# A change to a kernel

A Trainium2 kernel in raw Bass. Each change is traced through the code before it is run; then its result is given, and at the end why.

## The inputs

From the reference program:

~~~python
kernel_name = 'mk_adaln_d1_jaxref_r8_7c7725'
~~~

The reference program's inputs, by name, type and shape:

~~~text
L0_attn_x: float32 [8, 256, 256]
L0_attn_W_qkv: float32 [8192, 256]
L0_attn_W_z: float32 [4096, 256]
L0_attn_W_b: float32 [32, 256]
L0_attn_W_a: float32 [32, 256]
L0_attn_conv_w: float32 [8192, 1, 4]
L0_attn_dt_bias: float32 [32]
L0_attn_A_log: float32 [32]
L0_attn_norm_w: float32 [128]
L0_attn_W_out: float32 [256, 4096]
L0_ffn_gate_w: float32 [16, 256]
L0_ffn_W1: float32 [16, 176, 256]
L0_ffn_W2: float32 [16, 256, 176]
L0_ffn_W3: float32 [16, 176, 256]
L0_ffn_Ws1: float32 [352, 256]
L0_ffn_Ws2: float32 [256, 352]
L0_ffn_Ws3: float32 [352, 256]
L0_c: float32 [8, 256]
L0_wmod: float32 [256, 1536]
~~~

## The kernel

This version passes the check below. Parts that the changes do not touch are left out, as marked.

~~~python
import concourse.bass as bass
from concourse import mybir
from contextlib import ExitStack
HID, HEADS, DK, DV, VPH, TAPS = 256, 16, 128, 128, 2, 4
NV = HEADS * VPH
SEQS, T, P = 8, 256, 128
TOKENS = SEQS * T
TILES = TOKENS // P
PAIRS = 4
UNITS = PAIRS * HEADS
KH = HID // P
EXPERTS, INNER, SHARED = 16, 176, 352
# ... lines 13 to 16 left out
LEVELS = [2, 4, 8, 16, 32, 64]
LN_EPS, RMS_EPS = 1e-5, 1e-6
# ... lines 19 to 31 stand in the diff
def load_phase(nc, k, ins):
    ALU, ACT, fp32 = k.ALU, k.ACT, k.fp32
    with ExitStack() as ctx:
        def sb(name, shape):
            return ctx.enter_context(nc.sbuf_tensor(name, shape, fp32))
# ... lines 37 to 41 left out
        ps = ctx.enter_context(nc.psum_tensor("ps_mod", [P, 512], fp32))
# ... lines 43 to 49 stand in the diff
        @block.sync
        def _(sp):
            sp.dma_start(cT[:], ins["cT"]).then_inc(c_in, 16)
            sp.dma_start(wmod[:], ins["wmod"]).then_inc(wmod_in, 16)
            for dst, src in consts:
                sp.dma_start(dst[:], src).then_inc(const_in, 16)
            sp.wait_ge(const_in, 16 * len(consts))
            sp.wait_ge(x_in, 16)
        @block.scalar
        def _(act):
            act.dma_start(k.x[:], ins["x"]).then_inc(x_in, 16)
# ... lines 61 to 63 left out
        def _(pe):
# ... lines 65 to 72 left out
        def _(dve):
# ... lines 74 to 88 left out
def gate_phase(nc, k, m):
    ALU, ACT, fp32 = k.ALU, k.ACT, k.fp32
    with ExitStack() as ctx:
# ... lines 92 to 97 left out
        def _(dve):
# ... lines 99 to 116 left out
        def sb(nm, shape):
            return ctx.enter_context(nc.sbuf_tensor(f"{name}_{nm}", shape, fp32))
        def sem(nm):
            return ctx.enter_context(nc.semaphore(f"{name}_{nm}"))
# ... lines 121 to 187 left out
def decay_phase(nc, k):
    ALU, ACT, fp32, bf16 = k.ALU, k.ACT, k.fp32, k.bf16
    with ExitStack() as ctx:
        def sb(nm, shape, dt=fp32):
            return ctx.enter_context(nc.sbuf_tensor(nm, shape, dt))
# ... lines 193 to 196 left out
        before = sb("before", [NV, TOKENS])
        first = sb("first", [NV, TOKENS])
# ... lines 199 to 219 left out
        def _(act):
# ... lines 221 to 232 left out
        def _(dve):
# ... lines 234 to 256 left out
def split_in_three(dve, ALU, step, n, parts, middle, value, rows):
    for i, ins in enumerate((
# ... lines 259 to 262 left out
        ins().then_inc(step, 1)
        dve.wait_ge(step, n + i + 1)
def copy_split_parts(act, ACT, step, n, parts, middle, low, rows):
    act.wait_ge(step, n + 4)
# ... lines 267 to 273 stand in the diff
            return ctx.enter_context(nc.sbuf_tensor(nm, shape, dt))
        def two(nm, shape, dt=fp32):
            return [sb(f"{nm}{s}", shape, dt) for s in (0, 1)]
        def sem(nm):
            return ctx.enter_context(nc.semaphore(nm))
        W = two("W", [P, WCOLS + 16])
        WO = two("WO", [P, 2, HID])
        rawk = sb("rawk", [P, 2, T])
        rawv = [sb(f"rawv{v}", [P, 2, T]) for v in (0, 1)]
# ... lines 283 to 285 left out
        KQ = two("KQ", [P, 2, 2 * T])
        Ktok = two("Ktok", [P, 4, P])
        V = two("V", [P, 2, 2, 2, P])
        silz = two("silz", [P, 2, 2 * T])
        tw = two("tw", [P, 3, 4, 2])
        diagb = sb("diagb", [P, 2, 4, P])
# ... lines 292 to 300 stand in the diff
        R = sb("R", [P, 4, P])
# ... lines 302 to 312 left out
        def bank(step):
            return ps[:, place[STEP[step][0]], :]
        filled = {b: sem(f"filled_{b}") for b in BANK_ORDER}
        emptied = {b: sem(f"emptied_{b}") for b in BANK_ORDER}
        w_loaded = [sem("w_loaded0"), sem("w_loaded1")]
        wo_loaded = [sem("wo_loaded0"), sem("wo_loaded1")]
# ... lines 319 to 329 stand in the diff
        def wait_filled(eng, step, n):
            eng.wait_ge(filled[STEP[step][0]], count(step, n, 1))
        def wait_emptied(eng, step, n):
            eng.wait_ge(emptied[STEP[step][0]], count(step, n, 2))
        def wait_free(eng, step, n):
            eng.wait_ge(emptied[STEP[step][0]], count(step, n, 1))
        def fills(ins, step):
            ins.then_inc(filled[STEP[step][0]], 1)
        def empties(ins, step):
            ins.then_inc(emptied[STEP[step][0]], 1)
# ... lines 340 to 342 left out
        def half(t, b, g, second):
            return t.rearrange("p q (j two b) -> p q j two b", two=2, b=b)[:, 4 * g:4 * g + 4, :, second, :]
        def columns(t, b):
            return t.rearrange("p (q j b) -> p q j b", q=4, b=b)
# ... lines 347 to 353 left out
        def _(sp):
            def load(n, s):
                head = wh_in[n % HEADS] if isinstance(n, int) else \
                    wh_in[ds(n % HEADS, 1)].rearrange("a p n -> (a p) n")
                sp.dma_start(W[s][:], head).then_inc(w_loaded[s], 16)
# ... lines 359 to 365 left out
            with sp.Fori(1, UNITS // 2) as i:
                for s in (0, 1):
                    wait_filled(sp, "z1", 2 * i + (s - 2))
                    load(2 * i + s, s)
                    sp.wait_ge(projected, 2 * i + s)
                    load_wo(2 * i + s, s)
            wait_filled(sp, "z1", UNITS - 2)
            load(UNITS, 0)
            sp.wait_ge(w_loaded[0], 16 * (UNITS // 2 + 1))
            sp.wait_ge(w_loaded[1], 16 * (UNITS // 2))
            for s in (0, 1):
# ... lines 377 to 394 stand in the diff
                wait_free(pe, step, n)
# ... lines 396 to 407 left out
            def gram(c, n, s):
                step = f"gram{c}"
                if c == 0:
                    wait_emptied(pe, "Kback", n)
                wait_free(pe, step, n)
                for b in range(2):
                    j = 2 * b + c
                    last = pe.matmul(bank(step)[:, 256 * b:256 * b + 256], KQ[s][:, 0, j * P:(j + 1) * P],
                                     KQ[s][:, :, j * P:(j + 1) * P], start=True, stop=True)
                fills(last, step)
# ... lines 418 to 423 stand in the diff
                    turn("Kback", lambda j: Ktok[s][:, j, :], n, "Kt")
                elif part in ("V0t", "V1t"):
                    v = int(part[1])
                    turn(part, lambda j: rawv[v][:, j // 2, (j % 2) * P:(j % 2 + 1) * P], n, f"v{v}")
                elif part in ("dec0", "dec1"):
# ... lines 429 to 493 stand in the diff
                    for b in range(2):
                        last = pe.matmul(bank(step)[:, 256 * b:256 * b + 256],
# ... lines 496 to 511 stand in the diff
                    step = f"Ot{v}"
# ... lines 513 to 521 left out
                for v in (0, 1):
                    for j in range(4):
                        last = pe.matmul(yacc[:, j // 2, j % 2, :], gated[:, v, j * P:(j + 1) * P],
                                         WO[s][:, v, :],
# ... lines 526 to 547 stand in the diff
                for j in range(4):
                    last = act.activation(rawk[:, j // 2, (j % 2) * P:(j % 2 + 1) * P], bank("Kt")[:, j * P:(j + 1) * P], ACT.Square,
                                          accum_out=ksum[:, j:j + 1])
                last.then_inc(k_squared, 1)
            def key_back(n, s):
                wait_filled(act, "Kback", n)
                empties(act.activation(KQ[s][:, 0, :], bank("Kback"), ACT.Copy), "Kback")
            def values(v, n, s):
                step = f"V{v}t"
                wait_filled(act, step, n)
                empties(act.activation(V[s][:, :, :, v, :].rearrange("p c b n -> p b c n"),
                                       bank(step).rearrange("p (b c n) -> p b c n", b=2, c=2), ACT.Copy), step)
# ... lines 560 to 571 stand in the diff
                    last = act.activation(gated[:, q // 4, (q % 4) * P:(q % 4 + 1) * P], O[:, q, :], ACT.Square, accum_out=osum[:, q:q + 1])
                last.then_inc(o_squared, 1)
            def output_mean(u):
                act.wait_ge(o_squared, 2 * u + 2)
                act.activation(omean[:], osum[:], ACT.Copy, bias=RMS_EPS, scale=1.0 / DV).then_inc(o_meaned, 1)
            def unit(u, s):
# ... lines 578 to 626 stand in the diff
        def _(pool):
            def token_weights(n, s):
                wait_parity_free(pool, n)
                if isinstance(n, int):
                    src = k.tokw[:, 0:4, :].rearrange("p t (c h) -> p c t h", c=3)[:, :, :, 0:2]
                    pool.tensor_copy(tw[s][:], src).then_inc(tw_ready, 1)
# ... lines 633 to 639 left out
                if not isinstance(n, int):
                    wait_emptied(pool, "dec1", n - 1)
                pool.tensor_tensor(diagb[:], k.ident[:].unsqueeze(1).unsqueeze(1).broadcast_to([P, 2, 4, P]),
                                   tw[s][:, 2].rearrange("p t v -> p v t").unsqueeze(3).broadcast_to([P, 2, 4, P]),
                                   ALU.mult).then_inc(diag_ready, 1)
# ... lines 645 to 659 stand in the diff
                pool.tensor_tensor(oscale[:], omean[:], k.half[:], ALU.pow).then_inc(o_scaled, 1)
                pool.wait_ge(o_scaled, u + 1)
                for c in (0, 1):
                    pool.tensor_tensor(On[:, 4 * c:4 * c + 4, :], O[:, 4 * c:4 * c + 4, :],
                                       oscale[:, 4 * c:4 * c + 4].unsqueeze(2).broadcast_to([P, 4, P]),
                                       ALU.mult).then_inc(o_normed, 1)
            def unit(u, s):
# ... lines 667 to 700 stand in the diff
            def normalise_keys(n, s):
                dve.wait_ge(k_scaled, n + 1)
                empties(dve.tensor_tensor(Ktok[s][:], bank("Kt").rearrange("p (j n) -> p j n", j=4),
                                          kscale[:].unsqueeze(2).broadcast_to([P, 4, P]), ALU.mult), "Kt")
# ... lines 705 to 712 left out
            def key_products(c, n, s):
                step = f"gram{c}"
                if c == 0:
                    wait_emptied(dve, "dec0", n)
                    wait_emptied(dve, "dec1", n)
                    if not isinstance(n, int):
                        dve.wait_ge(u_ready, 2 * n)
                wait_filled(dve, step, n)
                src = bank(step).rearrange("p (b a t) -> p b a t", b=2, a=2)
                e = E[s][:, :, :, c, :].rearrange("p v b t -> p b v t")
                dve.tensor_tensor(Araw[:, c, :, :, 1:P],
                                  src[:, :, 0, 1:P].unsqueeze(2).broadcast_to([P, 2, 2, P - 1]),
                                  e[:, :, :, 0:P - 1], ALU.mult).then_inc(a_ready, 1)
                empties(dve.tensor_tensor(PT[s][:, c], src[:, :, 1, :].unsqueeze(2).broadcast_to([P, 2, 2, P]),
                                          e, ALU.mult), step)
            def level(b, g, u):
                step = f"T{b}_{g}"
                wait_filled(dve, step, u)
# ... lines 731 to 756 stand in the diff
                    b, v = q // 2, q % 2
                    last = dve.scalar_tensor_tensor(R[:, q, :], bank("KS")[:, q * P:(q + 1) * P],
                                                    tw[s][:, 0, 2 * b + 1, v:v + 1], V[s][:, 1, b, v, :],
                                                    ALU.mult, ALU.add)
# ... lines 761 to 771 stand in the diff
                                                     ALU.mult, ALU.mult), f"Ot{v}")
            for b in BANK_ORDER:
                dve.sem_inc(emptied[b], 1)
            for b in LEVELS:
# ... lines 776 to 786 stand in the diff
            key_products(1, 0, 0)
# ... lines 788 to 801 left out
def route_phase(nc, k):
# ... lines 803 to 805 left out
    with ExitStack() as ctx:
        def sb(nm, shape, dt=fp32):
            return ctx.enter_context(nc.sbuf_tensor(nm, shape, dt))
# ... lines 809 to 822 left out
        logits_done, exp_done, step, comb_done, turned, cleared, split_step = (
            ctx.enter_context(nc.semaphore(n)) for n in
            ("logits_done", "exp_done", "route_step", "comb_done", "route_turned", "csplit_cleared", "csplit_step"))
        block = ctx.enter_context(nc.Block())
        @block.tensor
        def _(pe):
# ... lines 829 to 838 left out
        def _(act):
            act.wait_ge(logits_done, 1)
            act.activation(score[:].rearrange("p t g e -> p (t g e)"), ps[:, 7, 0:TILES * EXPERTS], ACT.Exp,
                           scale=-1.0).then_inc(exp_done, 1)
            copy_split_parts(act, ACT, split_step, 1, k.csplit, middle, rows, EXPERTS)
        @block.vector
        def _(dve):
# ... lines 846 to 880 left out
            dve.tensor_tensor(comb[:], comb[:], total[:].unsqueeze(2).broadcast_to([P, TILES, EXPERTS]),
                              ALU.mult).then_inc(comb_done, 1)
# ... lines 883 to 890 left out
def experts_phase(nc, k, fw_in, fwt_in, w2t_in, esel_in, out):
    ALU, ACT, fp32 = k.ALU, k.ACT, k.fp32
# ... lines 893 to 904 stand in the diff
        silu = [sb(f"silu{s}", [P, 512]) for s in (0, 1)]
        inner = [sb(f"inner{s}", [P, 512]) for s in (0, 1)]
# ... lines 907 to 913 stand in the diff
        esel_loaded = sem("esel_loaded")
        block = ctx.enter_context(nc.Block())
        @block.sync
        def _(sp):
# ... lines 918 to 947 stand in the diff
                    pe.wait_ge(inner_ready, STEPS * p + m)
# ... lines 949 to 962 stand in the diff
                if isinstance(m, int) and m == 0 or not isinstance(m, int):
# ... lines 964 to 986 stand in the diff
# ... lines 987 to 995 left out
            act.wait_ge(stored, 16 * PAIRS)
        @block.vector
        def _(dve):
# ... lines 999 to 1018 left out
            with dve.Fori(0, PAIRS) as p:
# ... lines 1020 to 1033 left out
                dve.tensor_tensor(xs, xs, fadd[:].rearrange("p b c n -> p (b c) n"), ALU.add).then_inc(x_step, 1)
                dve.wait_ge(x_step, 3 * p + 3)
def adaln_layer(nc, ins, out):
    with ExitStack() as ctx:
# ... lines 1038 to 1052 stand in the diff
        k.dtb = sb("dtb", [NV, 1])
# ... lines 1054 to 1057 left out
        k.half = sb("half", [P, 8])
# ... lines 1059 to 1070 left out
def kernel(**inputs):
# ... lines 1072 to 1076 left out
    def halves(w):
        return w.T.reshape(KH, P, w.shape[0]).transpose(1, 0, 2)
    def columns(*parts):
        return np.concatenate(parts, axis=-1)
# ... lines 1081 to 1086 left out
    taps = np.concatenate([conv[HEADS * DK:2 * HEADS * DK].reshape(HEADS, 1, DK, TAPS),
# ... lines 1088 to 1101 left out
    m1 = np.where(i[:, None] == i, 1, np.where((i[:, None] // 2 == i // 2) & (i[:, None] < i), -1, 0))
    mlev = np.stack([np.where(i[:, None] == first_cols(b), 1,
# ... lines 1104 to 1106 left out
    dsel = r[:, None] % 32 == np.arange(NV)
# ... lines 1108 to 1112 left out
    arrays = {
# ... lines 1114 to 1116 left out
        "nw": a["L0_attn_norm_w"].reshape(DV, 1),
# ... lines 1118 to 1124 stand in the diff
    nc = bacc.Bacc("TRN2", target_bir_lowering=False, num_devices=1)
    ins, feed = {}, {}
    for name, value in arrays.items():
        value = np.ascontiguousarray(value)
        feed[f"in_{name}"] = value
        ins[name] = nc.dram_tensor(f"in_{name}", value.shape, mybir.dt.from_np(value.dtype),
# ... lines 1131 to 1135 left out
~~~

## The check

Each version is built for the chip and then run in the instruction-level simulator with its race detector on. The run must end, and the outputs must be finite and agree with the reference within bounds. A version can fail by a data race, a semaphore race, a deadlock, NaN or inf, wrong values, a read of memory that it has not written, or a refusal by the build. The simulator fills memory that was never written with NaN and refuses most reads of bytes that still belong to an earlier tile. The race detector takes semaphore waits and drains, with what follows from them, as order. Queue order serves between TensorE's matmuls and transposes, except in the row-tile case below; on another engine it does not order a compute instruction's write after an earlier compute instruction's read, whatever the distance. It also counts as data races, when nothing orders them, two engines on one PSUM bank and 32-partition quadrant, reads included; two matmuls from different row tiles of one tiling mode into one bank and quadrant; and two Pool instructions in which different Q7 cores both read or both write the same 16 partitions, the cores being counted from each operand's start partition. A wait on an engine's compute instruction covers its earlier compute instructions. Most reads of SBUF or PSUM bytes last written under another tensor's name are refused, padding included.

## Change 1, to the kernel above

~~~diff
--- before.py
+++ after.py
@@ -19,13 +19,14 @@
 WCOLS = KH * 6 * P
 SPLITS = 3
 BANK_ORDER = {
-    "A0": ["k", "v0", "v1", "V0t", "dec0", "gram0", "z0"],
-    "A1": ["q", "Kt", "Kback", "V1t", "dec1", "gram1", "z1"],
-    "P0": ["Xt0"] + [f"T{b}_0" for b in LEVELS] + ["Y0", "Y1", "Ot1"],
-    "P1": ["Xt1"] + [f"T{b}_1" for b in LEVELS] + ["S", "PY0"],
-    "P2": [f"XZ{b}_0" for b in LEVELS] + ["KS", "PY1"],
-    "P3": [f"XZ{b}_1" for b in LEVELS] + ["QS", "Ot0"],
+    "A0": ["k", "Kt", "v0", "V0t", "dec0", "gram0"],
+    "A1": ["q", "v1", "Kback", "V1t", "dec1", "gram1"],
+    "T0": [f"T{b}_0" for b in LEVELS] + ["Y0_0", "Y1_0", "Y2_0", "Y0_1", "Y1_1", "Y2_1"],
+    "T1": ["z0", "z1"] + [f"T{b}_1" for b in LEVELS],
+    "P0": ["Xt0"] + [f"XZ{b}_0" for b in LEVELS] + ["res1_0", "res2_0", "KS", "res1_1", "res2_1", "Ot1"],
+    "P1": ["Xt1"] + [f"XZ{b}_1" for b in LEVELS] + ["S", "QS", "PY0", "PY1", "Ot0"],
 }
+CONVOLVED = ["k", "q", "v1", "v0"]
 STEP = {s: (bank, i) for bank, steps in BANK_ORDER.items() for i, s in enumerate(steps)}
 class Kept:
     pass
@@ -43,7 +44,7 @@
         c_in, wmod_in, const_in, x_in, c_silu, mod_ready, step = (
             ctx.enter_context(nc.semaphore(n)) for n in
             ("c_in", "wmod_in", "const_in", "x_in", "c_silu", "mod_ready", "mod_step"))
-        consts = [(k.ident, ins["ident"]), (k.m1, ins["m1"]), (k.mlev, ins["mlev"]), (k.dsel, ins["dsel"]),
+        consts = [(k.ident, ins["ident"]), (k.ident16, ins["ident16"]), (k.m1, ins["m1"]), (k.mlev, ins["mlev"]), (k.dsel, ins["dsel"]),
                   (k.nw, ins["nw"]), (k.wab, ins["wab"]), (k.dtb, ins["dtb"]),
                   (k.alog, ins["alog"]), (k.gate, ins["gate"]), (k.low, ins["low"]), (k.low4, ins["low4"])]
         block = ctx.enter_context(nc.Block())
@@ -267,7 +268,7 @@
     act.activation(parts[32:32 + rows, :], middle[:], ACT.Copy)
     act.activation(parts[64:64 + rows, :], low[:], ACT.Copy)
 def attention_phase(nc, k, wh_in, wo_in):
-    ALU, ACT, fp32 = k.ALU, k.ACT, k.fp32
+    ALU, ACT, fp32, fp16, bf16 = k.ALU, k.ACT, k.fp32, k.fp16, k.bf16
     ds = bass.ds
     with ExitStack() as ctx:
         def sb(nm, shape, dt=fp32):
@@ -292,9 +293,12 @@
         E = two("E", [P, 2, 2, 2, P])
         Araw = sb("Araw", [P, 2, 2, 2, P])
         U = two("U", [P, 8, P])
+        U16 = sb("U16", [P, 8, P], fp16)
         PT = two("PT", [P, 2, 2, 2, P])
-        XZ = sb("XZ", [P, 2, 8, P])
-        N = {b: sb(f"N{b}", [P, 8, P]) for b in LEVELS}
+        XZ = two("XZ", [P, 2, 8, P], fp16)
+        N = {b: sb(f"N{b}", [P, 8, P], fp16) for b in LEVELS}
+        VB = two("VB", [P, 2, 2, P], bf16)
+        RB = sb("RB", [P, 4, P], bf16)
         Y = sb("Y", [P, 8, P])
         EY = sb("EY", [P, 2, 2, P])
         S = sb("S", [P, 2, 2 * DV])
@@ -319,11 +323,12 @@
         tap_last, taps = sem("tap_last"), sem("taps")
         k_squared, k_floored, k_scaled = sem("k_squared"), sem("k_floored"), sem("k_scaled")
         tw_ready, diag_ready = sem("tw_ready"), sem("diag_ready")
-        a_ready, u_ready, z_ready = sem("a_ready"), sem("u_ready"), sem("z_ready")
-        y0_copied, dqs_ready = sem("y0_copied"), sem("dqs_ready")
+        a_ready, u16_ready, u_ready, z_ready = sem("a_ready"), sem("u16_ready"), sem("u_ready"), sem("z_ready")
+        vb_ready, ey_ready, rb_ready = sem("vb_ready"), sem("ey_ready"), sem("rb_ready")
         o_squared, o_meaned, o_scaled, o_normed = (sem("o_squared"), sem("o_meaned"), sem("o_scaled"), sem("o_normed"))
         y_zeroed, projected, x_step = sem("y_zeroed"), sem("unit_projected"), sem("x_step")
         preset = sem("preset")
+        TAPS_OF = {"k": 0, "q": 1, "v0": 2, "v1": 3}
         def count(step, n, more):
             b, i = STEP[step]
             return n * len(BANK_ORDER[b]) + (i + more)
@@ -377,18 +382,19 @@
                 sp.wait_ge(wo_loaded[s], 16 * (UNITS // 2))
         @block.tensor
         def _(pe):
-            def project(step, n, s):
+            def project(step, n, s, halves=(0, 1)):
                 col = ["k", "q", "v0", "v1", "z0", "z1"].index(step)
                 if col == 0:
-                    loads = n // 2 + 1
-                    pe.wait_ge(w_loaded[s], 16 * loads)
+                    pe.wait_ge(w_loaded[s], 16 * (n // 2 + 1))
                 pair = (n // HEADS) % PAIRS
-                wait_free(pe, step, n)
-                for h in range(KH):
+                if 0 in halves:
+                    wait_free(pe, step, n)
+                for h in halves:
                     last = pe.matmul(bank(step), W[s][:, (h * 6 + col) * P:(h * 6 + col + 1) * P],
                                      k.hT[:, h, pair * 512:(pair + 1) * 512] if isinstance(n, int) else
                                      k.hT[:, h, ds(pair * 512, 512)], start=(h == 0), stop=(h == KH - 1))
-                fills(last, step)
+                if KH - 1 in halves:
+                    fills(last, step)
             def turn(step, source, n, ready):
                 if STEP[ready][0] != STEP[step][0]:
                     wait_emptied(pe, ready, n)
@@ -418,6 +424,8 @@
             def prepare(part, n, s):
                 if part in ("k", "q", "v0", "v1", "z0", "z1"):
                     project(part, n, s)
+                elif part[0] == "z":
+                    project(part[:2], n, s, (0,) if part.endswith("first") else (1,))
                 elif part == "Kt":
                     turn("Kt", lambda j: rawk[:, j // 2, (j % 2) * P:(j % 2 + 1) * P], n, "k")
                 elif part == "Kback":
@@ -429,65 +437,88 @@
                     spread_decay(int(part[3]), n)
                 else:
                     gram(int(part[4]), n, s)
-            def start_inverse(g, u):
-                step = f"Xt{g}"
+            def start_inverse(g, u, s):
                 pe.wait_ge(z_ready, 2 * u + (g + 1))
-                wait_free(pe, step, u)
-                for q in range(4):
-                    last = pe.transpose(bank(step)[:, q * P:(q + 1) * P], XZ[:, 1, 4 * g + q, :], k.ident[:])
-                fills(last, step)
+                four(f"Xt{g}", u, lambda q: XZ[s][:, 1, 4 * g + q, :], lambda q: k.ident16[:])
             def level(b, g, u, s, before):
                 step = f"T{b}_{g}"
                 wait_emptied(pe, before, u)
                 wait_free(pe, step, u)
                 for q in range(4):
-                    last = pe.matmul(columns(bank(step)[:, 0:256], b)[:, q], U[s][:, 4 * g + q, :],
-                                     half(XZ[:, 0], b, g, 0)[:, q], start=True, stop=True)
+                    last = pe.matmul(columns(bank(step)[:, 0:256], b)[:, q], U16[:, 4 * g + q, :],
+                                     half(XZ[s][:, 0], b, g, 0)[:, q], start=True, stop=True)
                 fills(last, step)
-            def update(b, g, u):
+            def update(b, g, u, s):
                 step = f"XZ{b}_{g}"
                 wait_emptied(pe, f"T{b}_{g}", u)
                 wait_free(pe, step, u)
                 if b != LEVELS[-1]:
                     for q in range(4):
-                        pe.matmul(columns(bank(step)[:, 0:256], b)[:, q], XZ[:, 1, 4 * g + q, :],
+                        pe.matmul(columns(bank(step)[:, 0:256], b)[:, q], XZ[s][:, 1, 4 * g + q, :],
                                   half(N[b][:], b, g, 0)[:, q], start=True, stop=True)
                 for q in range(4):
                     last = pe.matmul(columns(bank(step)[:, 256:512], b)[:, q], N[b][:, 4 * g + q, :],
-                                     half(XZ[:, 1], b, g, 1)[:, q], start=True, stop=True)
+                                     half(XZ[s][:, 1], b, g, 1)[:, q], start=True, stop=True)
                 fills(last, step)
             def four(step, u, left, right):
                 wait_free(pe, step, u)
                 for q in range(4):
                     last = pe.matmul(bank(step)[:, q * P:(q + 1) * P], left(q), right(q), start=True, stop=True)
                 fills(last, step)
+            def solve(i, c, u, s, right):
+                step = f"Y{i}_{c}"
+                wait_free(pe, step, u)
+                for q in range(4):
+                    last = pe.matmul(bank(step)[:, q * P:(q + 1) * P], XZ[s][:, 1, 4 * c + q, :], right(q),
+                                     start=(i == 0 and q == 0), stop=True, skip_group_check=True)
+                fills(last, step)
+            def residual(i, c, u, s):
+                wait_emptied(pe, f"Y{i - 1}_{c}", u)
+                four(f"res{i}_{c}", u, lambda q: U[s][:, 4 * c + q, :], lambda q: Y[:, 4 * c + q, :])
+            def refine(i, c, u, s):
+                wait_emptied(pe, f"res{i}_{c}", u)
+                solve(i, c, u, s, lambda q: RB[:, q, :])
             def unit(u, s):
                 n, t = u + 1, 1 - s
-                start_inverse(0, u)
-                start_inverse(1, u)
-                prepare("k", n, t)
-                between = {2: ["q"], 4: ["v0", "Kt"], 8: ["v1"], 16: [], 32: ["Kback", "V0t"], 64: []}
+                def also(*parts):
+                    for part in parts:
+                        prepare(part, n, t)
+                start_inverse(0, u, s)
+                start_inverse(1, u, s)
+                also("k")
+                beside = {2: ["q"], 4: ["Kt"], 8: [], 16: ["v1"], 32: ["v0"], 64: []}
                 before = ["Xt0", "Xt1"]
-                pe.wait_ge(u_ready, 2 * u + 2)
                 for b in LEVELS:
+                    if b == 16:
+                        also(*beside[b])
                     for g in (0, 1):
                         level(b, g, u, s, before[g])
+                    if b != 16:
+                        also(*beside[b])
                     for g in (0, 1):
-                        update(b, g, u)
+                        update(b, g, u, s)
                     before = [f"XZ{b}_0", f"XZ{b}_1"]
-                    for part in between[b]:
-                        prepare(part, n, t)
+                also("V0t")
                 wait_emptied(pe, before[0], u)
-                wait_emptied(pe, "V1t", u)
-                four("Y0", u, lambda q: XZ[:, 1, q, :], lambda q: V[s][:, 0, q // 2, q % 2, :])
-                prepare("V1t", n, t)
-                wait_emptied(pe, "Y0", u)
+                wait_emptied(pe, before[1], u)
+                pe.wait_ge(vb_ready, u + 1)
+                solve(0, 0, u, s, lambda q: VB[s][:, q // 2, q % 2, :])
+                also("Kback", "z0 first")
+                pe.wait_ge(u_ready, 2 * u + 2)
+                residual(1, 0, u, s)
+                also("z0 second")
+                refine(1, 0, u, s)
+                also("dec0", "V1t")
+                residual(2, 0, u, s)
+                refine(2, 0, u, s)
+                also("z1 first")
+                pe.wait_ge(ey_ready, u + 1)
                 wait_free(pe, "S", u)
                 for b in range(2):
                     last = pe.matmul(bank("S")[:, 256 * b:256 * b + 256], Ktok[s][:, 2 * b, :],
                                      EY[:, b, :, :].rearrange("p v n -> p (v n)"), start=True, stop=True)
                 fills(last, "S")
-                prepare("dec0", n, t)
+                also("dec1")
                 wait_emptied(pe, "S", u)
                 for step, kq in (("KS", 0), ("QS", 1)):
                     wait_free(pe, step, u)
@@ -496,16 +527,19 @@
                                          KQ[s][:, kq, (2 * b + 1) * P:(2 * b + 2) * P], S[:, b, :],
                                          start=True, stop=True)
                     fills(last, step)
-                prepare("dec1", n, t)
+                also("z1 second")
+                wait_emptied(pe, "Y2_0", u)
                 four("PY0", u, lambda q: PT[s][:, 0, q // 2, q % 2, :], lambda q: Y[:, q, :])
-                wait_emptied(pe, "KS", u)
-                wait_emptied(pe, before[1], u)
-                four("Y1", u, lambda q: XZ[:, 1, 4 + q, :], lambda q: R[:, q, :])
-                prepare("gram0", n, t)
-                wait_emptied(pe, "Y1", u)
+                pe.wait_ge(rb_ready, u + 1)
+                solve(0, 1, u, s, lambda q: RB[:, q, :])
+                also("gram0")
+                residual(1, 1, u, s)
+                refine(1, 1, u, s)
+                also("gram1")
+                residual(2, 1, u, s)
+                refine(2, 1, u, s)
+                wait_emptied(pe, "Y2_1", u)
                 four("PY1", u, lambda q: PT[s][:, 1, q // 2, q % 2, :], lambda q: Y[:, 4 + q, :])
-                for part in ("gram1", "z0", "z1"):
-                    prepare(part, n, t)
                 for c in (0, 1):
                     pe.wait_ge(o_normed, 2 * u + (c + 1))
                 for v in (0, 1):
@@ -526,22 +560,24 @@
                                          start=False, stop=True, skip_group_check=True)
                 last.then_inc(projected, 1)
             pe.sem_inc(projected, 1)
-            for part in ("k", "q", "v0", "Kt", "v1", "Kback", "V0t", "V1t", "dec0", "dec1",
-                         "gram0", "gram1", "z0", "z1"):
+            for part in ("k", "q", "Kt", "v1", "v0", "V0t", "Kback", "z0", "dec0", "V1t", "dec1", "z1",
+                         "gram0", "gram1"):
                 prepare(part, 0, 0)
             units(pe, unit)
         @block.scalar
         def _(act):
             def last_tap(g, n, s):
-                step = ("k", "q", "v0", "v1")[g]
-                out = (rawk[:].rearrange("p b t -> p (b t)"), KQ[s][:, 1, :],
-                       rawv[0][:].rearrange("p b t -> p (b t)"), rawv[1][:].rearrange("p b t -> p (b t)"))[g]
+                step = CONVOLVED[g]
+                out = {"k": rawk[:].rearrange("p b t -> p (b t)"), "q": KQ[s][:, 1, :],
+                       "v0": rawv[0][:].rearrange("p b t -> p (b t)"),
+                       "v1": rawv[1][:].rearrange("p b t -> p (b t)")}[step]
+                tap = WCOLS + TAPS * TAPS_OF[step] + TAPS - 1
                 if g == 0:
                     wait_parity_free(act, n)
                     if not isinstance(n, int):
                         act.wait_ge(k_squared, n)
                 wait_filled(act, step, n)
-                act.activation(out, bank(step), ACT.Copy, scale=W[s][:, WCOLS + 4 * g + 3:WCOLS + 4 * g + 4]) \
+                act.activation(out, bank(step), ACT.Copy, scale=W[s][:, tap:tap + 1]) \
                    .then_inc(tap_last, 1)
             def key_squares(n):
                 wait_filled(act, "Kt", n)
@@ -560,12 +596,23 @@
             def silu_z(v, n, s):
                 wait_filled(act, f"z{v}", n)
                 empties(act.activation(silz[s][:, v, :], bank(f"z{v}"), ACT.Silu), f"z{v}")
-            def take_inverse(b, g, u):
+            def round_values(s):
+                act.activation(VB[s][:], V[s][:, 0], ACT.Copy).then_inc(vb_ready, 1)
+            def take_inverse(b, g, u, s):
                 step = f"XZ{b}_{g}"
                 wait_filled(act, step, u)
-                if b != LEVELS[-1]:
-                    act.activation(half(XZ[:, 0], b, g, 0), columns(bank(step)[:, 0:256], b), ACT.Copy)
-                empties(act.activation(half(XZ[:, 1], b, g, 1), columns(bank(step)[:, 256:512], b), ACT.Copy), step)
+                if b == LEVELS[-1]:
+                    ins = act.activation(half(XZ[s][:, 1], b, g, 1), columns(bank(step)[:, 256:512], b), ACT.Copy)
+                else:
+                    x = XZ[s][:, 0, 4 * g, :]
+                    both = bass.AP(tensor=x.tensor, offset=x.offset,
+                                   ap=[[2 * 8 * P, P], [8 * P + b, 2], [2 * b, 256 // b], [1, b]])
+                    ins = act.activation(both, bank(step).rearrange("p (w j b) -> p w j b", w=2, b=b), ACT.Copy)
+                empties(ins, step)
+            def take_y(i, c, u):
+                step = f"Y{i}_{c}"
+                wait_filled(act, step, u)
+                return act.activation(Y[:, 4 * c:4 * c + 4, :].rearrange("p q n -> p (q n)"), bank(step), ACT.Copy)
             def output_squares(c, u):
                 wait_emptied(act, f"PY{c}", u)
                 for q in range(4 * c, 4 * c + 4):
@@ -578,49 +625,58 @@
                 n, t = u + 1, 1 - s
                 for g in (0, 1):
                     wait_filled(act, f"Xt{g}", u)
-                    empties(act.activation(XZ[:, 0, 4 * g:4 * g + 4, :].rearrange("p q n -> p (q n)"),
+                    empties(act.activation(XZ[s][:, 0, 4 * g:4 * g + 4, :].rearrange("p q n -> p (q n)"),
                                            bank(f"Xt{g}"), ACT.Copy), f"Xt{g}")
                 last_tap(0, n, t)
                 for b in LEVELS:
+                    if b == 4:
+                        last_tap(1, n, t)
                     for g in (0, 1):
-                        take_inverse(b, g, u)
-                    if b == 2:
-                        last_tap(1, n, t)
-                    elif b == 4:
-                        last_tap(2, n, t)
+                        take_inverse(b, g, u, s)
+                    if b == 4:
                         key_squares(n)
                     elif b == 8:
+                        last_tap(2, n, t)
+                    elif b == 32:
                         last_tap(3, n, t)
-                    elif b == 32:
-                        key_back(n, t)
-                        values(0, n, t)
-                wait_filled(act, "Y0", u)
-                act.activation(Y[:, 0:4, :].rearrange("p q n -> p (q n)"), bank("Y0"), ACT.Copy).then_inc(y0_copied, 1)
+                empties(take_y(0, 0, u), "Y0_0")
+                values(0, n, t)
+                empties(take_y(1, 0, u), "Y1_0")
+                key_back(n, t)
+                silu_z(0, n, t)
                 values(1, n, t)
+                act.wait_ge(ey_ready, u + 1)
+                empties(take_y(2, 0, u), "Y2_0")
                 wait_filled(act, "S", u)
                 empties(act.activation(S[:].rearrange("p b n -> p (b n)"), bank("S"), ACT.Copy), "S")
+                wait_emptied(act, "V1t", n)
+                round_values(t)
+                wait_emptied(act, "KS", u)
+                act.activation(RB[:], R[:], ACT.Copy).then_inc(rb_ready, 1)
                 wait_filled(act, "QS", u)
                 for q in range(4):
                     last = act.activation(DQS[:, q, :], bank("QS")[:, q * P:(q + 1) * P], ACT.Copy,
                                           scale=tw[s][:, 1, 2 * (q // 2) + 1, q % 2:q % 2 + 1])
                 empties(last, "QS")
+                empties(take_y(0, 1, u), "Y0_1")
                 wait_filled(act, "PY0", u)
                 empties(act.activation(O[:, 0:4, :].rearrange("p q n -> p (q n)"), bank("PY0"), ACT.Copy), "PY0")
-                wait_filled(act, "Y1", u)
-                empties(act.activation(Y[:, 4:8, :].rearrange("p q n -> p (q n)"), bank("Y1"), ACT.Copy), "Y1")
+                silu_z(1, n, t)
+                empties(take_y(1, 1, u), "Y1_1")
                 output_squares(0, u)
+                empties(take_y(2, 1, u), "Y2_1")
                 output_squares(1, u)
                 output_mean(u)
-                silu_z(0, n, t)
-                silu_z(1, n, t)
             for part in range(4):
                 last_tap(part, 0, 0)
-                if part == 2:
+                if part == 1:
                     key_squares(0)
+            values(0, 0, 0)
             key_back(0, 0)
-            values(0, 0, 0)
+            silu_z(0, 0, 0)
             values(1, 0, 0)
-            silu_z(0, 0, 0)
+            wait_emptied(act, "V1t", 0)
+            round_values(0)
             silu_z(1, 0, 0)
             units(act, unit)
         @block.gpsimd
@@ -645,15 +701,14 @@
             def key_scale(n):
                 pool.wait_ge(k_floored, n + 1)
                 pool.tensor_tensor(kscale[:], kfloor[:], k.half[:, 0:4], ALU.pow).then_inc(k_scaled, 1)
-            def add_identity(c, n, s):
+            def add_identity(c, out, ready):
+                pool.tensor_tensor(out[:, 4 * c:4 * c + 4, :], Araw[:, c].rearrange("p b v t -> p (b v) t"),
+                                   k.ident[:].unsqueeze(1).broadcast_to([P, 4, P]), ALU.add).then_inc(ready, 1)
+            def first_level(c, n, s):
                 pool.wait_ge(a_ready, 2 * n + (c + 1))
-                pool.tensor_tensor(U[s][:, 4 * c:4 * c + 4, :], Araw[:, c].rearrange("p b v t -> p (b v) t"),
-                                   k.ident[:].unsqueeze(1).broadcast_to([P, 4, P]), ALU.add).then_inc(u_ready, 1)
-            def first_level(c, n, s):
-                if not isinstance(n, int):
-                    wait_filled(pool, "Y1", n - 1)
-                pool.wait_ge(u_ready, 2 * n + (c + 1))
-                pool.tensor_tensor(XZ[:, 1, 4 * c:4 * c + 4, :], U[s][:, 4 * c:4 * c + 4, :],
+                add_identity(c, U16, u16_ready)
+                pool.wait_ge(u16_ready, 2 * n + (c + 1))
+                pool.tensor_tensor(XZ[s][:, 1, 4 * c:4 * c + 4, :], U16[:, 4 * c:4 * c + 4, :],
                                    k.m1[:].unsqueeze(1).broadcast_to([P, 4, P]), ALU.mult).then_inc(z_ready, 1)
             def output_norm(u):
                 pool.wait_ge(o_meaned, u + 1)
@@ -667,34 +722,36 @@
                 n, t = u + 1, 1 - s
                 token_weights(n, t)
                 key_scale(n)
-                output_norm(u)
-                add_identity(0, n, t)
-                add_identity(1, n, t)
                 first_level(0, n, t)
                 first_level(1, n, t)
+                output_norm(u)
+                for c in (0, 1):
+                    add_identity(c, U[t], u_ready)
             token_weights(0, 0)
             key_scale(0)
             for c in (0, 1):
-                add_identity(c, 0, 0)
+                first_level(c, 0, 0)
             for c in (0, 1):
-                first_level(c, 0, 0)
+                add_identity(c, U[0], u_ready)
             units(pool, unit)
         @block.vector
         def _(dve):
-            def convolve(g, n, s):
-                step = ("k", "q", "v0", "v1")[g]
-                out = (rawk[:], KQ[s][:, 1, :].rearrange("p (b t) -> p b t", b=2), rawv[0][:], rawv[1][:])[g]
+            def convolve(g, back, n, s):
+                step = CONVOLVED[g]
+                out = {"k": rawk[:], "q": KQ[s][:, 1, :].rearrange("p (b t) -> p b t", b=2),
+                       "v0": rawv[0][:], "v1": rawv[1][:]}[step]
                 src = bank(step).rearrange("p (b t) -> p b t", b=2)
-                dve.wait_ge(tap_last, 4 * n + (g + 1))
-                for back in (1, 2, 3):
-                    tap = WCOLS + 4 * g + 3 - back
-                    ins = dve.scalar_tensor_tensor(out[:, :, back:T], src[:, :, 0:T - back], W[s][:, tap:tap + 1],
-                                                   out[:, :, back:T], ALU.mult, ALU.add)
-                    if back < 3:
-                        ins.then_inc(taps, 1)
-                        dve.wait_ge(taps, 8 * n + (2 * g + back))
-                    else:
-                        empties(ins, step)
+                if back == 1:
+                    dve.wait_ge(tap_last, 4 * n + (g + 1))
+                else:
+                    dve.wait_ge(taps, 8 * n + (2 * g + back - 1))
+                tap = WCOLS + TAPS * TAPS_OF[step] + TAPS - 1 - back
+                ins = dve.scalar_tensor_tensor(out[:, :, back:T], src[:, :, 0:T - back], W[s][:, tap:tap + 1],
+                                               out[:, :, back:T], ALU.mult, ALU.add)
+                if back < 3:
+                    ins.then_inc(taps, 1)
+                else:
+                    empties(ins, step)
             def floor_keys(n):
                 dve.wait_ge(k_squared, n + 1)
                 dve.tensor_scalar(kfloor[:], ksum[:], 1e-24, None, ALU.max).then_inc(k_floored, 1)
@@ -731,26 +788,33 @@
                 i = LEVELS.index(b)
                 mask = k.mlev[:, i, :].rearrange("p (j b) -> p j b", b=b).unsqueeze(1).broadcast_to([P, 4, 64 // b, b])
                 empties(dve.tensor_tensor(half(N[b][:], b, g, 0), columns(bank(step)[:, 0:256], b), mask, ALU.mult), step)
+            def take_residual(i, c, u, right):
+                step = f"res{i}_{c}"
+                wait_filled(dve, step, u)
+                empties(dve.tensor_tensor(RB[:], right, bank(step).rearrange("p (q n) -> p q n", q=4),
+                                          ALU.subtract), step)
             def unit(u, s):
                 n, t = u + 1, 1 - s
-                for b in LEVELS:
-                    level(b, 0, u)
-                    level(b, 1, u)
-                    if b == 2:
-                        convolve(0, n, t)
-                    elif b == 4:
-                        convolve(1, n, t)
-                    elif b == 8:
-                        convolve(2, n, t)
-                        floor_keys(n)
-                    elif b == 16:
+                beside = [(g, back) for g in range(4) for back in (1, 2, 3)]
+                beside.insert(6, None)
+                for i, b in enumerate(LEVELS):
+                    for g in (0, 1):
+                        level(b, g, u)
+                        if (b, g) == (8, 0):
+                            floor_keys(n)
+                        if beside[2 * i + g]:
+                            convolve(*beside[2 * i + g], n, t)
+                    if b == 16:
                         normalise_keys(n, t)
-                        convolve(3, n, t)
-                dve.wait_ge(y0_copied, u + 1)
-                empties(dve.tensor_tensor(EY[:].rearrange("p b v n -> p b v n"),
-                                          bank("Y0").rearrange("p (b v n) -> p b v n", b=2, v=2),
-                                          E[s][:, :, :, 0, P - 1].rearrange("p v b -> p b v").unsqueeze(3)
-                                          .broadcast_to([P, 2, 2, P]), ALU.mult), "Y0")
+                convolve(*beside[-1], n, t)
+                values0 = V[s][:, 0].rearrange("p b v n -> p (b v) n")
+                take_residual(1, 0, u, values0)
+                take_residual(2, 0, u, values0)
+                wait_filled(dve, "Y2_0", u)
+                dve.tensor_tensor(EY[:].rearrange("p b v n -> p b v n"),
+                                  bank("Y2_0").rearrange("p (b v n) -> p b v n", b=2, v=2),
+                                  E[s][:, :, :, 0, P - 1].rearrange("p v b -> p b v").unsqueeze(3)
+                                  .broadcast_to([P, 2, 2, P]), ALU.mult).then_inc(ey_ready, 1)
                 scan(0, n, t)
                 wait_filled(dve, "KS", u)
                 for q in range(4):
@@ -761,11 +825,13 @@
                 empties(last, "KS")
                 scan(1, n, t)
                 key_products(0, n, t)
+                take_residual(1, 1, u, R[:])
+                key_products(1, n, t)
+                take_residual(2, 1, u, R[:])
                 wait_filled(dve, "PY1", u)
                 wait_emptied(dve, "QS", u)
                 empties(dve.tensor_tensor(O[:, 4:8, :].rearrange("p q n -> p (q n)"), bank("PY1"),
                                           DQS[:].rearrange("p q n -> p (q n)"), ALU.add), "PY1")
-                key_products(1, n, t)
                 for v in (0, 1):
                     wait_filled(dve, f"Ot{v}", u)
                     empties(dve.scalar_tensor_tensor(gated[:, v, :], bank(f"Ot{v}"), k.nw[:, 0:1], silz[s][:, v, :],
@@ -776,11 +842,12 @@
                 dve.tensor_copy(N[b][:], k.ident[:].unsqueeze(1).broadcast_to([P, 8, P]))
             dve.memset(Araw[:], 0.0).then_inc(preset, 1)
             dve.wait_ge(preset, 1)
-            for g in range(3):
-                convolve(g, 0, 0)
-            floor_keys(0)
-            normalise_keys(0, 0)
-            convolve(3, 0, 0)
+            for g in range(4):
+                for back in (1, 2, 3):
+                    convolve(g, back, 0, 0)
+                if g == 1:
+                    floor_keys(0)
+                    normalise_keys(0, 0)
             scan(0, 0, 0)
             scan(1, 0, 0)
             key_products(0, 0, 0)
@@ -893,12 +960,14 @@
     ds = bass.ds
     FULL = FTILES
     STEPS = FULL + 1
+    RING = 4
+    ROUNDS = FULL // RING
     with ExitStack() as ctx:
         def sb(nm, shape, dt=fp32):
             return ctx.enter_context(nc.sbuf_tensor(nm, shape, dt))
         def sem(nm):
             return ctx.enter_context(nc.semaphore(nm))
-        F = [sb(f"F{s}", [P, 3 * HID]) for s in (0, 1)]
+        F = [sb(f"F{r}", [P, 3 * HID]) for r in range(RING)]
         Ft = sb("Ft", [P, 4 * TAIL])
         F2t = sb("F2t", [TAIL, HID])
         esel = sb("esel", [97, FTILES, P], k.bf16)
@@ -907,7 +976,7 @@
         fadd = sb("fadd", [P, 2, 2, HID])
         ps = ctx.enter_context(nc.psum_tensor("ps_ffn", [P, 8, 512], fp32))
         yacc = ps[:, 0:2, :].rearrange("p b (c n) -> p b c n", c=2)
-        f_loaded, tail_loaded = [sem("f_loaded0"), sem("f_loaded1")], sem("tail_loaded")
+        f_loaded, tail_loaded = [sem(f"f_loaded{r}") for r in range(RING)], sem("tail_loaded")
         h_ready, silu_ready, half_gated, inner_ready, tile_done = (
             sem(n) for n in ("h_ready", "silu_ready", "half_gated", "inner_ready", "tile_done"))
         zeroed, x_step, stored = sem("f_zeroed"), sem("f_x_step"), sem("f_stored")
@@ -918,30 +987,31 @@
             sp.dma_start(Ft[:], fwt_in).then_inc(tail_loaded, 16)
             sp.dma_start(F2t[:], w2t_in).then_inc(tail_loaded, 16)
             sp.dma_start(esel[:], esel_in).then_inc(esel_loaded, 16)
-            def load(m, s):
+            def load(m, r):
                 src = fw_in[m] if isinstance(m, int) else fw_in[ds(m, 1)].rearrange("a p n -> (a p) n")
-                sp.dma_start(F[s][:], src).then_inc(f_loaded[s], 16)
-            load(0, 0)
-            load(1, 1)
+                sp.dma_start(F[r][:], src).then_inc(f_loaded[r], 16)
+            for r in range(RING):
+                load(r, r)
             with sp.Fori(0, PAIRS) as p:
-                with sp.Fori(1, FULL // 2) as i:
-                    for s in (0, 1):
-                        sp.wait_ge(tile_done, STEPS * p + 2 * i + s)
-                        load(2 * i + s, s)
-                for s in (0, 1):
-                    sp.wait_ge(tile_done, STEPS * p + (FULL + s))
-                    load(s, s)
-            sp.wait_ge(f_loaded[0], 16 * (PAIRS * FULL // 2 + 1))
-            sp.wait_ge(f_loaded[1], 16 * (PAIRS * FULL // 2 + 1))
+                with sp.Fori(1, ROUNDS) as i:
+                    for r in range(RING):
+                        sp.wait_ge(tile_done, STEPS * p + RING * i + (r - RING + 2))
+                        load(RING * i + r, r)
+                for r in range(RING):
+                    sp.wait_ge(tile_done, STEPS * p + (FULL - RING + r + 2))
+                    load(r, r)
+            for r in range(RING):
+                sp.wait_ge(f_loaded[r], 16 * (PAIRS * ROUNDS + 1))
         @block.tensor
         def _(pe):
-            def up(p, m, s):
+            def up(p, i, r):
+                m, s = RING * i + r, r % 2
                 tail = isinstance(m, int) and m == FULL
                 rows = TAIL if tail else P
                 if tail:
                     pe.wait_ge(tail_loaded, 32)
                 else:
-                    pe.wait_ge(f_loaded[s], 16 * (p * (FULL // 2) + (m // 2 if isinstance(m, int) else m // 2) + 1))
+                    pe.wait_ge(f_loaded[r], 16 * (p * ROUNDS + i + 1))
                 if isinstance(m, int) and m == 0:
                     pe.wait_ge(inner_ready, STEPS * p + 1)
                 else:
@@ -949,14 +1019,15 @@
                 for w in (0, 1):
                     for h in range(KH):
                         wt = Ft[:, (2 * w + h) * TAIL:(2 * w + h + 1) * TAIL] if tail else \
-                            F[s][:, (2 * w + h) * P:(2 * w + h + 1) * P]
+                            F[r][:, (2 * w + h) * P:(2 * w + h + 1) * P]
                         last = pe.matmul(ps[0:rows, 2 + 3 * s + w, :], wt, k.hT[:, h, ds(512 * p, 512)],
                                          start=(h == 0), stop=(h == KH - 1))
                 if not tail:
                     sel = esel[:, m, :] if isinstance(m, int) else esel[:, ds(m, 1), :].rearrange("p a n -> p (a n)")
                     last = pe.matmul(ps[:, 4 + 3 * s, :], sel, k.csplit[:, ds(512 * p, 512)], start=True, stop=True)
                 last.then_inc(h_ready, 1)
-            def down(p, m, s):
+            def down(p, i, r):
+                m, s = RING * i + r, r % 2
                 tail = isinstance(m, int) and m == FULL
                 rows = TAIL if tail else P
                 pe.wait_ge(inner_ready, STEPS * p + m + 2)
@@ -964,23 +1035,25 @@
                     pe.wait_ge(zeroed, p + 1)
                 for j in range(4):
                     last = pe.matmul(yacc[:, j // 2, j % 2, :], inner[s][0:rows, j * P:(j + 1) * P],
-                                     F2t[:] if tail else F[s][:, 2 * HID:3 * HID],
+                                     F2t[:] if tail else F[r][:, 2 * HID:3 * HID],
                                      start=False, stop=True, skip_group_check=True)
                 last.then_inc(tile_done, 1)
             pe.sem_inc(tile_done, 1)
             pe.wait_ge(esel_loaded, 16)
             with pe.Fori(0, PAIRS) as p:
                 up(p, 0, 0)
-                with pe.Fori(0, FULL // 2 - 1) as i:
-                    up(p, 2 * i + 1, 1)
-                    down(p, 2 * i, 0)
-                    up(p, 2 * i + 2, 0)
-                    down(p, 2 * i + 1, 1)
-                up(p, FULL - 1, 1)
-                down(p, FULL - 2, 0)
-                up(p, FULL, 0)
-                down(p, FULL - 1, 1)
-                down(p, FULL, 0)
+                with pe.Fori(0, ROUNDS - 1) as i:
+                    for r in range(RING - 1):
+                        up(p, i, r + 1)
+                        down(p, i, r)
+                    up(p, i + 1, 0)
+                    down(p, i, RING - 1)
+                for r in range(RING - 1):
+                    up(p, ROUNDS - 1, r + 1)
+                    down(p, ROUNDS - 1, r)
+                up(p, ROUNDS, 0)
+                down(p, ROUNDS - 1, RING - 1)
+                down(p, ROUNDS, 0)
         @block.scalar
         def _(act):
             def gate(j, s, rows):
@@ -1038,15 +1111,16 @@
         def sb(name, shape, dt=mybir.dt.float32):
             return ctx.enter_context(nc.sbuf_tensor(name, shape, dt))
         k = Kept()
-        k.fp32, k.bf16 = mybir.dt.float32, mybir.dt.bfloat16
+        k.fp32, k.bf16, k.fp16 = mybir.dt.float32, mybir.dt.bfloat16, mybir.dt.float16
         k.ALU, k.ACT, k.AX = mybir.AluOpType, mybir.ActivationFunctionType, mybir.AxisListType
         k.x = sb("x", [P, TILES, HID])
         k.hT = sb("hT", [P, KH, TOKENS])
         k.gates = sb("gates", [P, SEQS, HID])
         k.modT = sb("modT", [P, 12, SEQS])
         k.ident = sb("ident", [P, P])
-        k.m1 = sb("m1", [P, P])
-        k.mlev = sb("mlev", [P, len(LEVELS), 64])
+        k.ident16 = sb("ident16", [P, P], k.fp16)
+        k.m1 = sb("m1", [P, P], k.fp16)
+        k.mlev = sb("mlev", [P, len(LEVELS), 64], k.fp16)
         k.dsel = sb("dsel", [96, NV], k.bf16)
         k.nw = sb("nw", [P, 1])
         k.wab = sb("wab", [P, KH, 64])
@@ -1118,7 +1192,8 @@
         "wo": a["L0_attn_W_out"].T.reshape(HEADS, 2, DV, HID).transpose(0, 2, 1, 3).reshape(HEADS, DV, -1),
         "gate": halves(a["L0_ffn_gate_w"]), "fw": fw, "fwt": fwt, "w2t": inner2[full:],
         "cT": halves(a["L0_c"]), "wmod": a["L0_wmod"].reshape(KH, P, -1).transpose(1, 0, 2),
-        "ident": np.eye(P, dtype=np.float32), "m1": m1.astype(np.float32), "mlev": mlev.astype(np.float32),
+        "ident": np.eye(P, dtype=np.float32), "ident16": np.eye(P, dtype=np.float16),
+        "m1": m1.astype(np.float16), "mlev": mlev.astype(np.float16),
         "dsel": dsel.astype(ml_dtypes.bfloat16), "esel": esel.astype(ml_dtypes.bfloat16),
         "low": low.astype(np.float32), "low4": low[:, :GROUPS, :GROUPS].astype(np.float32),
     }
~~~

### Trace

1. Diff in order.
- BANK_ORDER: six banks, P2/P3 replaced by T0/T1; CONVOLVED = k, q, v1, v0.
- consts: `ident16`. Buffers: U16, XZ doubled in fp16, N fp16, VB and RB bf16.
- Semaphores: u16_ready, vb_ready, ey_ready, rb_ready added; y0_copied and dqs_ready dropped.
- PE: `project` by halves, `solve`/`residual`/`refine`, new interleaving and prologue.
- ACT: one merged `take_inverse`, `take_y`, `round_values`.
- Pool: first level from U16; U later. DVE: convolve split by tap, `take_residual`, EY.
- Experts: ring of 4 F tiles; m1, mlev, ident16 in fp16.

2. Bank order against PE issue order, unit u. A0: k, Kt (b=4), v0 (b=32), V0t, dec0, gram0. A1: q, v1 (before level 16), Kback, V1t, dec1, gram1. T0: six T, then Y0_0 … Y2_1. T1: z0, z1 of n, then T of unit n. P0: Xt0, six XZ, res1_0, res2_0, KS, res1_1, res2_1, Ot1. P1: Xt1, six XZ, S, QS, PY0, PY1, Ot0. Each matches its list, so `count` gives right thresholds. The prologue k,q,Kt,v1,v0,V0t,Kback,z0,dec0,V1t,dec1,z1,gram0,gram1 matches too. `place` is left out; the printed lines show no mismatch.

3. Does the solve accumulate properly? `start=(i == 0 and q == 0)`: the first matmul clears the bits of all of T0 over 128 partitions. q=1..3 find clear bits and overwrite; i=1,2 find set bits and add. The Trainium skill's PSUM page states exactly this idiom of one first_mm per bank for disjoint columns. No other step sits in T0 between Y0_c and Y2_c. For z0, h=0 and h=1 straddle residual matmuls in P0, and T1 gets nothing between. Values are kept.

4. Is the algebra right? `residual` gives U^T·Y; `take_residual` gives right − U^T·Y; `refine` adds Z^T of that. Z starts from U16 times m1, so Z approximates U's inverse, and two fp32 residual corrections repair fp16 and bf16 rounding. After Y2 the bank holds the sum.

5. Merged ACT write: base XZ[s][:,0,4g], row 2·8·128 = 2048, dims [1024+b,2], [2b,256/b], [1,b]. For b=2: w=0 touches X offsets 0,1,4,5,…; w=1 starts at 1024+2, which is Z's second halves. Source "(w j b)" with j=128 takes columns 0–255, then 256–511. For b=32: j=8, span 8·64=512 elements. This equals the former two activations; b=64 keeps only Z.

6. DVE/ACT/PE deadlock trip. `beside` has 13 entries: 0–2 k, 3–5 q, 6 None, 7–9 v1, 10–12 v0. T2_0: k1; T2_1: k2; T4_0: k3; so k is emptied before Kt must go, and Kt precedes XZ4. ACT then takes XZ4 and runs key_squares; DVE's floor_keys after T8_0 is met. T8_1 finishes q; PE's v1 before level 16 is free. normalise_keys follows T16_1, freeing A0 for v0 after levels 32. v0's last tap follows T64_1, before DVE needs res1_0; V0t then passes. Tap counts: g=1, back=3 waits 8n+4, reached by its second increment.

7. Second half. Y0_0 needs vb_ready u+1 (one prologue increment). u_ready 2u+2 comes from Pool's previous unit, after output_norm, which the previous PE unit itself needs. V1t waits for Kback emptied: ACT key_back follows take_y(1,0), whose fill is issued earlier. z1 first needs silu_z(0), which needs z0 second, already issued. ACT waits ey_ready, DVE waits Y2_0, which PE issues beforehand. dec1 waits V1t, emptied before that wait. RB from R waits KS, which DVE does after scan(0); dec0 is earlier. res1_1 follows gram0, matching DVE's key_products(0) then take_residual(1,1); gram1 precedes res2_1, matching key_products(1). ACT's take_y(2,1) precedes PY1 and output_squares(1). No cycle appears.

8. Bank conflict on Y2_0: DVE reads T0 for EY, then ACT reads it. `act.wait_ge(ey_ready, u + 1)` orders them; Y0_1 waits for ACT's emptied. T1's handover between ACT (z) and DVE (T) passes through PE's wait_free. Closed.

9. RB, one buffer, writers DVE, DVE, ACT, DVE, DVE. DVE's second write waits res2_0, issued after Y1_0's reads. ACT's write waits KS emptied; DVE had waited KS, issued after Y2_0. DVE's third waits res1_1, behind Y0_1. The next unit waits its own res1_0, behind Y2_1. R written by DVE is reread by DVE at res1_1: that fill follows rb_ready, which follows KS emptied. Ordered.

10. Y: take_y(1,0) waits Y1_0, after res1_0 read Y; take_y(2,0) likewise after res2_0. PY0 waits Y2_0 emptied, PY1 waits Y2_1 emptied. EY feeds S behind ey_ready.

11. U16 is single: Pool rewrites it after a_ready 2n+1, incremented by DVE after KS of unit u, hence after all levels. Pool's own earlier read of U16 precedes z_ready, which PE waited for, so that is ordered. Pool's read after write has `pool.wait_ge(u16_ready, …)`; both start at partition 0. U[t] adds follow first_level(1)'s a_ready 2n+2. Araw's next write waits u_ready 2n, and those adds follow the U16 adds.

12. XZ[t] was last read in unit n−2; DVE's Ot waits there precede a_ready of n. VB[t]: ACT has waited on later PE fills; `wait_emptied(act, "V1t", n)` also covers values(0). First reads: Pool writes Z, ACT writes X from Xt, N comes from the preset. ident16 is loaded by DMA under const_in.

13. Operands: fp16 pairs in levels, fp16 with bf16 in solve, fp32 pairs in residual. The Trainium skill states no rule against the fp16/bf16 pair; the builder's view stays a small doubt. PSUM outputs are fp32; DVE takes one PSUM input; Pool touches only SBUF. Space: N falls by 12 KiB, XZ stays level, U16, VB, RB add 5 KiB; the experts' extra 6 KiB lies in another phase.

14. Experts: 16·176+352 = 3168 = 24·128+96, so FULL=24, ROUNDS=6, STEPS=25. down(m) leaves tile_done 25p+m+2. Slot r, trip i: wait 25p+4i+r−2, which is m=4(i−1)+r. The last reload waits 25p+22+r, m=20+r. f_loaded wait p=3, i=5: 16·24; final 16·25. PE's loop runs i=0..4, then r=0..2, tail m=24 on s=0; s=r%2 equals m%2. Sound.

15. Forecast weighing: no fault was met. The riskiest new access is the shared RB, closed by `act.wait_ge`-style waits on KS and `pe.wait_ge(rb_ready, u + 1)`. What remains is numeric tolerance of the fp16 inverse and the mixed matmul types. A pass is expected.

Verdict before the run: it passes the check (chance of passing: 77 in 100).

### Result

The version passed the check.

## Why change 1 passed

A near version deadlocked:

~~~text
DeadlockException: Deadlock detected!
simulate(): machine quiescent with 45 timeline(s) still parked — deadlock:
  core 0 I-1646: parked on SemWait { wait: SyncWait { sync_type: semaphore, id: 123, ant_name: Some("filled_T1"), wait_mode: sem_ge_imm, wait_value: Some(7), wait_reg: None }, receive_overhead_ns: 8 }
  core 0 I-1999: parked on SemWait { wait: SyncWait { sync_type: semaphore, id: 143, ant_name: Some("a_ready"), wait_mode: sem_ge_imm, wait_value: Some(1), wait_reg: None }, receive_overhead_ns: 35 }
[cut]
~~~

From that version to this one:

~~~diff
--- before.py
+++ after.py
@@ -23,5 +23,5 @@
     "A1": ["q", "v1", "Kback", "V1t", "dec1", "gram1"],
     "T0": [f"T{b}_0" for b in LEVELS] + ["Y0_0", "Y1_0", "Y2_0", "Y0_1", "Y1_1", "Y2_1"],
-    "T1": [f"T{b}_1" for b in LEVELS] + ["z0", "z1"],
+    "T1": ["z0", "z1"] + [f"T{b}_1" for b in LEVELS],
     "P0": ["Xt0"] + [f"XZ{b}_0" for b in LEVELS] + ["res1_0", "res2_0", "KS", "res1_1", "res2_1", "Ot1"],
     "P1": ["Xt1"] + [f"XZ{b}_1" for b in LEVELS] + ["S", "QS", "PY0", "PY1", "Ot0"],
~~~

The easiest place to break is the order inside a bank list. `count` returns `n * len(BANK_ORDER[b]) + (i + more)`, so a step's place fixes its thresholds, and PE must issue a bank's steps in list order, the prologue included. The prologue prepares `z0` and `z1` for n = 0 before any `T` step exists.

With `"T1": ["z0", "z1"] + ...`, `z0` has i = 0: `wait_free` asks emptied_T1 for 1, which `dve.sem_inc(emptied[b], 1)` gives, and `silu_z` asks filled_T1 for 1. In unit u the six `T` steps of u complete the round of 8, and `z0` of u+1 asks for 8(u+1)+1, as issued.

The near version put `z0` after six `T` steps, i = 6. ACT then asks filled_T1 for 7, exactly the value parked in I-1646, and PE's `wait_free` asks emptied_T1 for 7 with 1 there. PE is likely parked in the cut part. PE never reaches gram0, so DVE never raises a_ready, and I-1999, likely Pool's `first_level`, stays on a_ready 1. The rule comes from the code; the message confirms the numbers. The other new sharing is ordered too: `act.wait_ge(ey_ready, u + 1)` for bank T0, and the KS and rb_ready waits for RB.

The trace in hindsight. The forecast was right. Step 2 decided it: it compares every bank list with the PE issue order and with the prologue, and notes that T1 holds z0 and z1 of n before the T steps of unit n, the very lines that differ in the near version. It does not run `count` on T1; the numbers are 1 here and 7 there. Step 15 names RB as the riskiest access instead, which is sound but not where the near version broke. The result settles the doubt of step 13 about the builder and the fp16 with bf16 matmul, and the doubt of step 15 about tolerance in the simulator. Step 2 did not see the left-out `place`. The chip was not run.

To carry over. When a change regroups steps into shared banks whose thresholds come from list position, compare each list with the issue order in both the prologue and the unit, and work out the first threshold of any step the prologue issues for the next unit ahead of the current one.
